# A change to a kernel

A Trainium2 kernel in Tile. Each change is traced through the code before it is run; then its result is given, and at the end why.

## The inputs

From the reference program:

~~~python
kernel_name = 'mk_gnn_resnorm_d1_gnn_r8_42d599'
_drawn_inputs = setup_inputs
def setup_inputs(seed: int=0):
    np.random.seed(seed)
    _w = jnp.asarray
    def _rec_inputs():
        import jax
        import jax.numpy as jnp
        _gk = jax.random.key(seed)
        x = -0.000202 + 1 * jax.random.normal(jax.random.fold_in(_gk, 1), (6250, 128), jnp.float32)
        src = jax.random.randint(jax.random.fold_in(_gk, 2), (100000,), 0, 6250, jnp.int32)
        dst = jnp.minimum((6250 * jax.random.uniform(jax.random.fold_in(_gk, 3), (100000,)) ** 2.0).astype(jnp.int32), 49999)
        _o = jnp.argsort(dst, stable=True)
        src = src[_o]
        dst = dst[_o]
        return (x, src, dst)
    x, src, dst = _rec_inputs()
    def _L0_gnn_setup():
        import jax, jax.numpy as jnp
        import numpy as np
        N_NODES = 6250
        N_EDGES = 100000
        NODE_DIM = 128
        HIDDEN = 256
        def _glorot(key, shape):
            fan_in, fan_out = (shape[0], shape[1])
            lim = np.sqrt(6.0 / (fan_in + fan_out)).astype(np.float32)
            return jax.random.uniform(key, shape, jnp.float32, -lim, lim)
        key = jax.random.key(seed)
        ks = jax.random.split(key, 12)
        node_features = jax.random.normal(ks[0], (N_NODES, NODE_DIM), jnp.float32)
        edge_index = jax.random.randint(ks[1], (2, N_EDGES), 0, N_NODES, jnp.int64)
        return {'node_features': node_features, 'edge_index': edge_index, 'Wm1': _glorot(ks[2], (2 * NODE_DIM, HIDDEN)), 'bm1': jnp.zeros((HIDDEN,), jnp.float32), 'Wm2': _glorot(ks[3], (HIDDEN, HIDDEN)), 'bm2': jnp.zeros((HIDDEN,), jnp.float32), 'Wm3': _glorot(ks[4], (HIDDEN, NODE_DIM)), 'bm3': jnp.zeros((NODE_DIM,), jnp.float32), 'Wn1': _glorot(ks[5], (2 * NODE_DIM, HIDDEN)), 'bn1': jnp.zeros((HIDDEN,), jnp.float32), 'Wn2': _glorot(ks[6], (HIDDEN, NODE_DIM)), 'bn2': jnp.zeros((NODE_DIM,), jnp.float32)}
    _L0_gnn_all = _L0_gnn_setup()
    _L0_gnn_in = {k: v for k, v in _L0_gnn_all.items() if k in ('Wm1', 'bm1', 'Wm2', 'bm2', 'Wm3', 'bm3', 'Wn1', 'bn1', 'Wn2', 'bn2')}
    del _L0_gnn_all
    return {'x': x, 'src': src, 'dst': dst, 'L0_gnn_Wm1': _L0_gnn_in['Wm1'], 'L0_gnn_bm1': _L0_gnn_in['bm1'], 'L0_gnn_Wm2': _L0_gnn_in['Wm2'], 'L0_gnn_bm2': _L0_gnn_in['bm2'], 'L0_gnn_Wm3': _L0_gnn_in['Wm3'], 'L0_gnn_bm3': _L0_gnn_in['bm3'], 'L0_gnn_Wn1': _L0_gnn_in['Wn1'], 'L0_gnn_bn1': _L0_gnn_in['bn1'], 'L0_gnn_Wn2': _L0_gnn_in['Wn2'], 'L0_gnn_bn2': _L0_gnn_in['bn2']}
def setup_inputs(seed=0):
    import zlib
    import numpy as np
    out = dict(_drawn_inputs(seed))
    spreads = {'L0_gnn_bm1': (0.0, 0.79),
     'L0_gnn_bm2': (0.0, 0.382),
     'L0_gnn_bm3': (0.0, 0.382),
     'L0_gnn_bn1': (0.0, 0.1),
     'L0_gnn_bn2': (0.0, 0.1)}
    factors = {}
    for name, (base, spread) in spreads.items():
        noise = np.random.default_rng([zlib.crc32(name.encode()), seed]).standard_normal(out[name].shape)
        drawn = base * np.exp(spread * noise) if base else spread * noise
        out[name] = jnp.asarray(drawn.astype(out[name].dtype))
    for name, factor in factors.items():
        out[name] = (out[name] * factor).astype(out[name].dtype)
    return out
~~~

## The kernel

This version passes the check below.

~~~python
from contextlib import ExitStack
import concourse.bass as bass
import concourse.tile as tile
from concourse import mybir
from concourse.bass import ds
from concourse.masks import make_identity
from concourse._compat import with_exitstack
F32 = mybir.dt.float32
BF16 = mybir.dt.bfloat16
I32 = mybir.dt.int32
AF = mybir.ActivationFunctionType
ALU = mybir.AluOpType
AX = mybir.AxisListType
ENG = mybir.EngineType
PSUM = bass.MemoryType.PSUM
DRAM = bass.MemoryType.DRAM
P = 128
EPS = 1e-5
NONE = 16384
WN = 32
WB = 21
@with_exitstack
def kernel_body(
    ctx: ExitStack,
    tc: tile.TileContext,
    x: bass.AP,
    src: bass.AP,
    dst: bass.AP,
    wm1: bass.AP,
    bm1: bass.AP,
    wm2: bass.AP,
    bm2: bass.AP,
    wm3: bass.AP,
    bm3: bass.AP,
    wn1: bass.AP,
    bn1: bass.AP,
    wn2: bass.AP,
    bn2: bass.AP,
    out: bass.AP,
):
    nc = tc.nc
    N, D = x.shape
    E = src.shape[0]
    H = wm1.shape[1]
    HC = H // P
    GT = 4
    GE = GT * P
    NG = -(-E // GE)
    NGF = E // GE
    LAST = E - NGF * GE
    LT = -(-LAST // P)
    NT = -(-N // P)
    NTF = N // P
    NPAD = NT * P
    NQ = 2 * WN
    R = NG // 2
    assert D == P and HC == 2 and NG == NGF + 1 and NG == 2 * R and R <= P
    assert LT == 2 and N < NONE and GT * WN == P
    assert N - 1 + WB + 1 <= NPAD and 3 * WB + 1 == NQ
    const = ctx.enter_context(tc.tile_pool(name="const", bufs=1))
    dram = ctx.enter_context(tc.tile_pool(name="dram", bufs=1, space=DRAM))
    srcT = const.tile([P, NG, GT], I32, name="srcT")
    dloc = const.tile([P, NG, GT], F32, name="dloc")
    pbase = const.tile([P, NG, 2], F32, name="pbase")
    tilei = const.tile([1, NG * GT], I32, name="tilei")
    morei = const.tile([1, NG], I32, name="morei")
    groups_i = const.tile([1, 1], I32, name="groups_i")
    x_sb = const.tile([P, NT, D], F32, name="x_sb")
    xT = const.tile([P, NT * P], F32, name="xT")
    acc = const.tile([P, HC + 1, NPAD], F32, name="acc")
    atab = dram.tile([NT * P, H], F32, name="atab")
    btab = dram.tile([NPAD, 3, H], BF16, name="btab")
    rtab = dram.tile([NT * P], F32, name="rtab")
    ident = const.tile([P, P], F32, name="ident")
    make_identity(nc, ident)
    ones = const.tile([P, P], F32, name="ones")
    nc.vector.memset(ones, 1.0)
    iota_n = const.tile([P, 1, WN], F32, name="iota_n")
    nc.gpsimd.iota(iota_n, pattern=[[0, 1], [1, WN]], base=0, channel_multiplier=0,
                   allow_small_or_imprecise_dtypes=True)
    nc.vector.memset(iota_n[:, :, WB:], 4.0 * NONE)
    p_i = const.tile([P, 1], I32, name="p_i")
    for h in range(2):
        nc.gpsimd.iota(p_i[h * NQ:(h + 1) * NQ, :], pattern=[[0, 1]], base=0, channel_multiplier=1)
    nc.vector.tensor_scalar(p_i, p_i, 43.0, None, op0=ALU.mult)
    nc.vector.tensor_scalar(p_i, p_i, 7, None, op0=ALU.logical_shift_right)
    iota_p = const.tile([P, 1], F32, name="iota_p")
    past = const.tile([P, 1], F32, name="past")
    nc.vector.tensor_copy(iota_p, p_i)
    nc.vector.tensor_scalar(past, iota_p, float(WB), 4.0 * NONE, op0=ALU.is_ge, op1=ALU.mult)
    nc.vector.tensor_add(iota_p, iota_p, past)
    eps = const.tile([P, 1], F32, name="eps")
    nc.vector.memset(eps, EPS)
    def load_rows(eng, t, edges):
        row = 2 * GE
        full = E // row // 16 * 16
        eng.dma_start(t[:full, :], edges[: full * row].rearrange("(r e) -> r e", e=row))
        for r in range(full, R):
            n = min(row, E - r * row)
            eng.dma_start(t[r:r + 1, :n], edges[r * row:r * row + n].rearrange("(r e) -> r e", r=1))
    w1 = const.tile([P, 2, H], F32, name="w1")
    w2 = const.tile([P, HC, H], F32, name="w2")
    w3 = const.tile([P, HC, D], F32, name="w3")
    b1 = const.tile([P, HC], F32, name="b1")
    b2 = const.tile([P, HC], F32, name="b2")
    nb2 = const.tile([P, 1, H], F32, name="nb2")
    b3 = const.tile([P, 1], F32, name="b3")
    b23 = const.tile([P, 1], F32, name="b23")
    bu1 = const.tile([P, HC], F32, name="bu1")
    bu2 = const.tile([P, 1, D], F32, name="bu2")
    edge = ExitStack()
    ld = edge.enter_context(tc.tile_pool(name="ld", bufs=4, side="right"))
    with tc.tile_pool(name="prep", bufs=1) as prep, tc.tile_pool(
        name="brow", bufs=5
    ) as brow, tc.tile_pool(name="pp", bufs=4, space=PSUM) as pp, tc.tile_pool(
        name="pb", bufs=3, space=PSUM
    ) as pb:
        src_i = prep.tile([R, 2 * GE], I32, name="src_i")
        dst_i = prep.tile([R, 2 * GE], I32, name="dst_i", tag="dst_i")
        tail = E // (2 * GE) // 16 * 16
        nc.vector.memset(src_i[tail:, :], 0)
        nc.vector.memset(dst_i[tail:, :], NONE)
        with tc.high_priority():
            nc.scalar.dma_start(w1, wm1.rearrange("(k p) h -> p k h", p=P))
            load_rows(nc.scalar, dst_i, dst)
            load_rows(nc.gpsimd, src_i, src)
            with nc.allow_non_contiguous_dma(reason="a bias, one value a partition"):
                nc.gpsimd.dma_start(b1, bm1.rearrange("(c p) -> p c", p=P))
                nc.gpsimd.dma_start(b2, bm2.rearrange("(c p) -> p c", p=P))
                nc.gpsimd.dma_start(b3, bm3.rearrange("(c p) -> p c", p=P))
                nc.gpsimd.dma_start(bu1, bn1.rearrange("(c p) -> p c", p=P))
            nc.gpsimd.dma_start(nb2[:, 0, :], bm2.rearrange("(o h) -> o h", o=1).to_broadcast([P, H]))
            nc.gpsimd.dma_start(bu2[:, 0, :], bn2.rearrange("(o h) -> o h", o=1).to_broadcast([P, D]))
            t = 0
            for n in (2, 2, 4, 8, 8, 8, 8, 8):
                n = min(n, NTF - t)
                nc.sync.dma_start(
                    x_sb[:, t:t + n, :],
                    x[t * P:(t + n) * P, :].rearrange("(t p) d -> p t d", p=P),
                )
                t += n
            assert t == NTF
            nc.sync.dma_start(x_sb[:N - NTF * P, NTF, :], x[NTF * P:, :])
        nc.sync.dma_start(w2, wm2.rearrange("(k p) h -> p k h", p=P))
        nc.sync.dma_start(w3, wm3.rearrange("(k p) h -> p k h", p=P))
        nc.vector.memset(xT[:, N:], 0.0)
        PIECE = NPAD // 8
        for c in range(HC + 1):
            for k in range(8):
                nc.gpsimd.memset(acc[:, c, k * PIECE:(k + 1) * PIECE], 0.0)
        dst_f = prep.tile([R, 2, GE], F32, name="dst_f")
        nc.vector.tensor_copy(dst_f.rearrange("r s e -> r (s e)"), dst_i)
        RT = 2 * GT
        RW = RT + 2
        lm = prep.tile([R, RW, 1], F32, name="lm")
        least = lm[:, :RT, 0]
        most = prep.tile([R, RT], F32, name="most")
        real = prep.tile([R, 2, GE], F32, name="real", tag="dst_i")
        nc.vector.tensor_reduce(least, dst_f.rearrange("r s (j e) -> r (s j) e", j=GT), AX.X, ALU.min)
        nc.vector.tensor_scalar_min(least, least, float(N - 1))
        nc.vector.scalar_tensor_tensor(real, dst_f, float(N), dst_f, op0=ALU.is_lt, op1=ALU.mult)
        nc.vector.tensor_reduce(most, real.rearrange("r s (j e) -> r (s j) e", j=GT), AX.X, ALU.max)
        src_f = prep.tile([R, 2, GT, P], F32, name="src_f", tag="dst_i")
        for s in range(2):
            nc.vector.tensor_copy(src_f[:, s].rearrange("r u (h e) -> r u h e", h=2),
                                  src_i[:, s * GE:(s + 1) * GE].rearrange("r (h u e) -> r u h e", h=2, u=GT))
        span_i = prep.tile([R, RT], I32, name="span_i")
        nc.vector.tensor_tensor(most, most, least, op=ALU.max)
        nc.vector.tensor_sub(most, most, least)
        nc.vector.tensor_scalar(span_i, most, 5.0, 0.0, op0=ALU.subtract, op1=ALU.max)
        nc.vector.tensor_scalar(span_i, span_i, 4, None, op0=ALU.logical_shift_right)
        more = prep.tile([R, RT], F32, name="more")
        nc.vector.tensor_copy(more, span_i)
        nc.vector.tensor_reduce(lm[:, RT:, 0], more.rearrange("r (s j) -> r s j", s=2), AX.X, ALU.max)
        order = ExitStack()
        order.enter_context(tc.manual_schedule(engines={ENG.PE}))
        FIRST = 12
        def products(t0, m, k):
            pbt = pb.tile([P, 2, H], F32, name="pbt")
            for a in range(m):
                nc.tensor.matmul(pbt[:, a, :], xT[:, (t0 + a) * P:(t0 + a + 1) * P], w1[:, k, :],
                                 start=True, stop=True)
            return pbt
        def a_table(t0):
            m = min(2, NT - t0)
            pbt = products(t0, m, 0)
            bt = brow.tile([P, 2 * 3 * H], BF16, name="bt")
            rows = bt[:, :2 * 2 * H].bitcast(F32).rearrange("p (t h) -> p t h", t=2)
            if t0 >= FIRST and t0 // 2 % 3:
                nc.vector.tensor_copy(rows[:, :m], pbt[:, :m])
            else:
                nc.scalar.copy(rows[:, :m], pbt[:, :m])
            nc.sync.dma_start(atab[t0 * P:(t0 + m) * P, :].rearrange("(t p) h -> p t h", p=P), rows[:, :m])
        def b_table(t0):
            m = min(2, NT - t0)
            pbt = products(t0, m, 1)
            bt = brow.tile([P, 2 * 3 * H], BF16, name="bt").rearrange("p (t c h) -> p t c h", t=2, c=3)
            rest = brow.tile([P, 2, H], F32, name="rest", bufs=2)
            nc.scalar.copy(bt[:, :m, 0], pbt[:, :m])
            nc.vector.tensor_sub(rest[:, :m], pbt[:, :m], bt[:, :m, 0])
            nc.scalar.copy(bt[:, :m, 1], rest[:, :m])
            nc.vector.tensor_sub(bt[:, :m, 2], rest[:, :m], bt[:, :m, 1])
            nc.scalar.dma_start(btab[t0 * P:(t0 + m) * P].rearrange("(t p) c h -> p t c h", p=P), bt[:, :m])
        def turn(t0):
            m = min(4, NT - t0)
            pt = pp.tile([P, 4, P], F32, name="pt", tag="pp")
            for i in range(m):
                n = min(P, N - (t0 + i) * P)
                nc.tensor.transpose(pt[:, i, :n], x_sb[:n, t0 + i, :], ident[:n, :n])
            w = min(m * P, N - t0 * P)
            nc.scalar.copy(xT[:, t0 * P:t0 * P + w], pt.rearrange("p i n -> p (i n)")[:, :w])
        def a_rows(t0):
            if t0 + 4 < NT:
                turn(t0 + 4)
            for t in range(t0, min(t0 + 4, NT), 2):
                a_table(t)
        turn(0)
        for t0 in range(0, FIRST, 4):
            a_rows(t0)
        def spread_out(k, n):
            diag = prep.tile([R, GT, R], F32, name="diag", bufs=2)
            nc.vector.tensor_tensor(diag[:, :n], ident[:R, :R].rearrange("p (o r) -> p o r", o=1).to_broadcast([R, n, R]),
                                    lm[:, k:k + n].to_broadcast([R, n, R]), op=ALU.mult)
            spread = pp.tile([P, GT, R], F32, name="spread", tag="pp")
            nc.tensor.matmul(spread[:, :n], ones[:R, :], diag[:, :n], start=True, stop=True)
            return spread[:, :n]
        base = prep.tile([P, R, RT], F32, name="base")
        for k in range(2):
            spread = spread_out(k * GT, GT)
            nc.vector.tensor_copy(base[:, :, k * GT:(k + 1) * GT], spread.rearrange("p w r -> p r w"))
        nc.vector.tensor_copy(tilei, base[0:1].rearrange("p r w -> p (r w)"))
        for h in range(2):
            half = slice(h * 2 * WN, (h + 1) * 2 * WN)
            for k in range(2):
                nc.vector.tensor_scalar(pbase[half, :, k].rearrange("p (r s) -> p r s", s=2),
                                        base[half, :, 2 * h + k::GT], iota_p[half], None, op0=ALU.add)
        spread = spread_out(RT, 2)
        more_w = prep.tile([1, NG], F32, name="more_w")
        nc.vector.tensor_copy(more_w.rearrange("p (r w) -> p r w", w=2), spread[0:1].rearrange("p w r -> p r w"))
        nc.vector.tensor_copy(morei, more_w)
        most_more = prep.tile([1, 1], F32, name="most_more")
        nc.vector.tensor_reduce(most_more, more_w[:, :NGF], AX.X, ALU.max)
        nc.vector.tensor_scalar(groups_i, most_more, 1.0, float(NGF), op0=ALU.min, op1=ALU.mult)
        for s in range(2):
            ps = pp.tile([P, GT, R], F32, name="ps", tag="pp")
            pd = pp.tile([P, GT, R], F32, name="pd", tag="pp")
            for j in range(GT):
                nc.tensor.transpose(pd[:, j, :], dst_f[:, s, j * P:(j + 1) * P], ident[:R, :R])
                nc.tensor.transpose(ps[:, j, :], src_f[:, s, j, :], ident[:R, :R])
            nc.vector.tensor_copy(
                srcT.rearrange("p (r s) j -> p s j r", s=2)[:, s], ps)
            nc.vector.tensor_sub(
                dloc.rearrange("p (r s) j -> p s j r", s=2)[:, s], pd,
                base[:, :, s * GT:(s + 1) * GT].rearrange("p r j -> p j r"))
        for t0 in range(FIRST, NT, 4):
            a_rows(t0)
        pb3 = pp.tile([P, 1], F32, name="pb3", tag="pp")
        for c in range(HC):
            nc.tensor.matmul(pb3, w3[:, c, :], b2[:, c:c + 1], start=(c == 0), stop=(c == HC - 1))
        nc.vector.tensor_add(b23, b3, pb3)
        nc.vector.tensor_scalar(nb2, nb2, -1.0, None, op0=ALU.mult)
        for t0 in range(0, NT, 2):
            b_table(t0)
    dst_row = dst.rearrange("(o e) -> o e", o=1)
    late = ctx.enter_context(tc.tile_pool(name="late", bufs=1))
    wu1 = w1
    wu2 = late.tile([P, HC, D], F32, name="wu2")
    nc.sync.dma_start(wu1, wn1.rearrange("(k p) h -> p k h", p=P))
    nc.sync.dma_start(wu2, wn2.rearrange("(k p) h -> p k h", p=P))
    with edge, tc.tile_pool(name="wk", bufs=2) as wk, tc.tile_pool(
        name="p1", bufs=4, space=PSUM
    ) as p1, tc.tile_pool(name="p2", bufs=2, space=PSUM) as p2, tc.tile_pool(
        name="pa", bufs=2, space=PSUM
    ) as pa:
        NH2 = 4
        h2s = [wk.tile([P, GT, H + 1], F32, name=f"h2_{i}", bufs=1) for i in range(NH2)]
        for t in h2s:
            nc.vector.memset(t[:, :, H:], 1.0)
        def fetch(idx, nt, firsts):
            ag = ld.tile([P, GT, H], F32, name="ag", bufs=4)
            for j in range(GT):
                nc.gpsimd.indirect_dma_start(
                    out=ag[:, j, :], out_offset=None, in_=atab[:, :],
                    in_offset=bass.IndirectOffsetOnAxis(ap=idx[:, j:j + 1], axis=0))
            bw = ld.tile([P, 2, H], BF16, name="bw", bufs=4)
            for j, first in enumerate(firsts):
                terms = btab[ds(first, WB + 1)].rearrange("n c h -> (n c) h")
                nc.sync.dma_start(bw[j // 2 * NQ:(j // 2 + 1) * NQ, j % 2, :], terms[:NQ])
            return ag, bw
        def destinations(g, ng):
            db = ld.tile([P, 2, 2 * P], I32, name="db", bufs=2)
            for h in range(2):
                edges = dst_row[:, ds(g * GE, ng * GE)].rearrange("o (s e) -> o s e", s=ng)
                edges = edges[:, :, h * 2 * P:(h + 1) * 2 * P]
                nc.scalar.dma_start(db[h * NQ:(h + 1) * NQ, :ng, :], edges.to_broadcast([NQ, ng, 2 * P]))
            return [db[:, k, :] for k in range(ng)]
        def last_destinations():
            db = ld.tile([P, 2, 2 * P], I32, name="db", bufs=2)
            nc.vector.memset(db, NONE)
            nc.scalar.dma_start(db[:NQ, 0, :LAST], dst_row[:, NGF * GE:].to_broadcast([NQ, LAST]))
            return [db[:, 0, :]]
        def hot(db, pb_cols, dl, nt):
            n = nt * WN
            oht = wk.tile([P, 2, P], BF16, name="oht", bufs=4)
            for k in range(2):
                nc.vector.tensor_scalar(oht[:n, k, :], db[:n, k * P:(k + 1) * P], pb_cols[:n, k:k + 1], None,
                                        op0=ALU.is_equal)
            oh = wk.tile([P, GT, WN], F32, name="oh", bufs=6)
            nc.vector.tensor_tensor(oh[:, :nt, :], iota_n.to_broadcast([P, nt, WN]),
                                    dl.rearrange("p (j o) -> p j o", o=1).to_broadcast([P, nt, WN]),
                                    op=ALU.is_equal)
            return oht, oh
        halves = [slice(h * NQ, (h + 1) * NQ) for h in range(2)]
        def first_layer(groups):
            phs = [[p1.tile([P, HC, 2 * P], F32, name="ph") for _ in range(nt // 2)] for _, _, _, nt in groups]
            for (ag, bw, oht, nt), ph in zip(groups, phs):
                for c in range(HC):
                    for u in range(GT):
                        for h in range(nt // 2):
                            nc.tensor.matmul(ph[h][:, c, u * NQ:(u + 1) * NQ], ag[halves[h], u, c * P:(c + 1) * P],
                                             ident[halves[h], halves[h]], is_transpose=True,
                                             start=(c == 0 and u == 0), stop=False, skip_group_check=True)
            h1s = []
            for (ag, bw, oht, nt), ph in zip(groups, phs):
                for c in range(HC):
                    for k in range(2):
                        for h in range(nt // 2):
                            nc.tensor.matmul(ph[h][:, c, k * P:(k + 1) * P], bw[halves[h], k, c * P:(c + 1) * P],
                                             oht[halves[h], k, :], start=False, stop=True, skip_group_check=True)
                h1 = wk.tile([P, HC, GE], F32, name="h1", bufs=4)
                for c in range(HC):
                    for h in range(nt // 2):
                        nc.scalar.activation(h1[:, c, h * 2 * P:(h + 1) * 2 * P], ph[h][:, c, :], AF.Relu,
                                             bias=b1[:, c:c + 1])
                h1s.append(h1)
            return h1s
        def second_layer(h1, h2, nt):
            for j0 in range(0, nt, 2):
                ph2 = p2.tile([P, 2, H], F32, name="ph2")
                for a in range(2):
                    for c in range(HC):
                        nc.tensor.matmul(ph2[:, a, :], h1[:, c, (j0 + a) * P:(j0 + a + 1) * P],
                                         w2[:, c, :], start=(c == 0), stop=(c == HC - 1))
                nc.vector.tensor_tensor(h2[:, j0:j0 + 2, :H], ph2, nb2.to_broadcast([P, 2, H]), op=ALU.max)
        def sums(oh, h2, nt):
            n = nt * WN
            pg = pa.tile([P, H + 1], F32, name="pg")
            for j in range(nt):
                nc.tensor.matmul(pg[j * WN:(j + 1) * WN, :], oh[:, j, :], h2[:, j, :],
                                 start=True, stop=True, skip_group_check=True)
            part = wk.tile([P, H + 1], F32, name="part")
            nc.scalar.copy(part[:n, :], pg[:n, :])
            return part
        def add_up(groups):
            pts = [pa.tile([P, 2, HC + 1, NQ], F32, name="pt", tag="pg") for _ in range(2)]
            for a, (part, _, nt) in enumerate(groups):
                for c in range(HC + 1):
                    for h in range(nt // 2):
                        rows = part[halves[h], c * P:(c + 1) * P] if c < HC else part[halves[h], H:].to_broadcast([NQ, P])
                        nc.tensor.matmul(pts[h][:, a, c, :], rows, ident[halves[h], halves[h]], is_transpose=True,
                                         start=True, stop=True, skip_group_check=True)
            for a, (_, firsts, _) in enumerate(groups):
                for j, first in enumerate(firsts()):
                    window = acc[:, :, ds(first, WB)]
                    k = j % 2 * WN
                    nc.vector.tensor_add(window, window, pts[j // 2][:, a, :, k:k + WB])
        def load_bases(ap, n, engine):
            return [nc.values_load(
                ap[:, k:k + 1], engines=(engine,), min_val=0, max_val=N - 1,
                skip_runtime_bounds_check_because="the least of a window's destinations, or that "
                "and further windows, held to the nodes") for k in range(n)]
        x2 = x_sb
        def double(t):
            n = min(P, N - t * P)
            nc.vector.scalar_tensor_tensor(x2[:n, t, :], x_sb[:n, t, :], 2.0, bu2[:n, 0, :],
                                           op0=ALU.mult, op1=ALU.add)
        def bases(g, nt, engine):
            return load_bases(tilei[0:1, g * GT:(g + 1) * GT], nt, engine)
        st = {}
        for i in range(R + 4):
            for t in range(2 * i - 4, 2 * i - 2):
                if 0 <= t < NT:
                    double(t)
            if i < R:
                st[i] = []
                full = min(2, NGF - 2 * i)
                dbs = destinations(2 * i, full)
                if full < 2:
                    dbs += last_destinations()
                for g in (2 * i, 2 * i + 1):
                    nt = GT if g < NGF else LT
                    st[i].append(dict(g=g, nt=nt, got=fetch(srcT[:, g, :], nt, bases(g, nt, ENG.SP)), db=dbs.pop(0)))
            pair = st.get(i - 1, [])
            for s in pair:
                g, nt = s["g"], s["nt"]
                s["oht"], s["oh"] = hot(s["db"], pbase[:, g, :], dloc[:, g, :nt], nt)
            ended = st.pop(i - 4, None)
            if ended:
                add_up([(s["part"], lambda s=s: bases(s["g"], s["nt"], ENG.DVE), s["nt"]) for s in ended])
            if pair:
                for s, h1 in zip(pair, first_layer([(*s.pop("got"), s.pop("oht"), s["nt"]) for s in pair])):
                    s["h1"] = h1
            for s in st.get(i - 3, []):
                s["part"] = sums(s["oh"], s["h2"], s["nt"])
            for s in st.get(i - 2, []):
                s["h2"] = h2s[s["g"] % NH2]
                second_layer(s["h1"], s["h2"], s["nt"])
        assert not st
        order.close()
        def further(g, nt):
            more = nc.values_load(
                morei[0:1, ds(g, 1)], min_val=0, max_val=N // 16,
                skip_runtime_bounds_check_because="the difference of two nodes over 16")
            with tc.For_i(0, more, 1):
                for t, by in ((tilei[0:1, ds(g * GT, GT)], float(WB)), (pbase[:, ds(g, 1), :], float(WB)),
                              (dloc[:, ds(g, 1), :], -float(WB))):
                    nc.vector.tensor_scalar(t, t, by, None, op0=ALU.add)
                idx = wk.tile([P, GT], I32, name="idx")
                nc.vector.tensor_copy(idx, srcT[:, ds(g, 1), :].rearrange("p o j -> p (o j)"))
                pbc = wk.tile([P, 2], F32, name="pbc")
                nc.vector.tensor_copy(pbc, pbase[:, ds(g, 1), :].rearrange("p o k -> p (o k)"))
                dl = wk.tile([P, GT], F32, name="dl")
                nc.vector.tensor_copy(dl, dloc[:, ds(g, 1), :].rearrange("p o j -> p (o j)"))
                ti = wk.tile([1, GT], I32, name="ti")
                nc.vector.tensor_scalar_min(ti, tilei[0:1, ds(g * GT, GT)], float(N - 1))
                ag, bw = fetch(idx, nt, load_bases(ti, nt, ENG.SP))
                db, = destinations(g, 1) if nt == GT else last_destinations()
                oht, oh = hot(db, pbc, dl[:, :nt], nt)
                h1, = first_layer([(ag, bw, oht, nt)])
                second_layer(h1, h2s[0], nt)
                add_up([(sums(oh, h2s[0], nt), lambda: load_bases(ti, nt, ENG.DVE), nt)])
        groups = nc.values_load(
            groups_i[0:1, 0:1], min_val=0, max_val=NGF,
            skip_runtime_bounds_check_because="0 or the number of groups, by its computation")
        with tc.For_i(0, groups, 1) as g:
            further(g, GT)
        further(NGF, LT)
    NB = 4 * P
    with tc.tile_pool(name="nd", bufs=2) as nd, tc.tile_pool(name="nr", bufs=1) as nr, tc.tile_pool(
        name="pm", bufs=2, space=PSUM
    ) as pm, tc.tile_pool(name="pu", bufs=4, space=PSUM) as pu, tc.tile_pool(
        name="po", bufs=2, space=PSUM
    ) as po:
        NC = NT * P // P
        rcol = nr.tile([P, NC], F32, name="rcol")
        nc.sync.dma_start(rcol, acc[0:1, HC, :NT * P].rearrange("o (p n) -> o p n", n=NC))
        nc.vector.tensor_scalar_max(rcol, rcol, 1.0)
        nc.vector.reciprocal(rcol, rcol)
        nc.sync.dma_start(rtab.rearrange("(p n) -> p n", n=NC), rcol)
        rrow = rtab.rearrange("(o n) -> o n", o=1)
        for n0 in range(0, N, NB):
            w = min(NB, N - n0)
            nodes = slice(n0, n0 + w)
            rc = nd.tile([P, NB], F32, name="rc", bufs=4)
            nc.sync.dma_start(rc[:, :w], rrow[:, nodes].to_broadcast([P, w]))
            some = nd.tile([P, NB], F32, name="some")
            nc.vector.tensor_scalar_min(some[:, :w], acc[:, HC, nodes], 1.0)
            mean = nd.tile([P, HC, NB], F32, name="mean")
            for c in range(HC):
                nc.vector.tensor_mul(mean[:, c, :w], acc[:, c, nodes], rc[:, :w])
            puts = []
            for c in range(HC):
                put = pu.tile([P, NB], F32, name="put")
                nc.tensor.matmul(put[:, :w], wu1[:, 0, c * P:(c + 1) * P], xT[:, nodes], start=True, stop=False)
                puts.append(put)
            pmt = pm.tile([P, NB], F32, name="pmt")
            for c in range(HC):
                nc.tensor.matmul(pmt[:, :w], w3[:, c, :], mean[:, c, :w], start=(c == 0), stop=(c == HC - 1))
            agg = some
            nc.vector.scalar_tensor_tensor(agg[:, :w], some[:, :w], b23, pmt[:, :w],
                                           op0=ALU.mult, op1=ALU.add)
            u = nd.tile([P, HC, NB], F32, name="u")
            for c in range(HC):
                nc.tensor.matmul(puts[c][:, :w], wu1[:, 1, c * P:(c + 1) * P], agg[:, :w], start=False, stop=True)
                nc.scalar.activation(u[:, c, :w], puts[c][:, :w], AF.Relu, bias=bu1[:, c:c + 1])
            k = -(-w // P)
            r = min(P, w)
            t0 = n0 // P
            pot = po.tile([P, 4, D], F32, name="pot")
            for i in range(k):
                for c in range(HC):
                    nc.tensor.matmul(pot[:r, i, :], u[:, c, i * P:i * P + r], wu2[:, c, :],
                                     start=(c == 0), stop=(c == HC - 1))
            y = nd.tile([P, 4, D], F32, name="y")
            nc.vector.tensor_add(y[:r, :k, :], x2[:r, t0:t0 + k, :], pot[:r, :k, :])
            st = nd.tile([P, 4, 6], F32, name="st")
            mv = nd.tile([P, 4, 2], F32, name="mv")
            for i in range(k):
                nc.vector.bn_stats(st[:r, i, :], y[:r, i, :])
                nc.vector.bn_aggr(mv[:r, i, :], st[:r, i, :])
            sd = nd.tile([P, 4], F32, name="sd")
            nc.scalar.activation(sd[:r, :k], mv[:r, :k, 1], AF.Sqrt, bias=eps[:r])
            rs = nd.tile([P, 4], F32, name="rs")
            nc.vector.reciprocal(rs[:r, :k], sd[:r, :k])
            sh = nd.tile([P, 4], F32, name="sh")
            nc.vector.scalar_tensor_tensor(sh[:r, :k], mv[:r, :k, 0], -1.0, rs[:r, :k],
                                           op0=ALU.mult, op1=ALU.mult)
            o = nd.tile([P, 4, D], F32, name="o")
            for i in range(k):
                nc.scalar.activation(o[:r, i, :], y[:r, i, :], AF.Identity, bias=sh[:r, i:i + 1],
                                     scale=rs[:r, i:i + 1])
            if r == P:
                nc.sync.dma_start(out[nodes, :].rearrange("(t p) d -> p t d", p=P), o[:, :k, :])
            else:
                nc.sync.dma_start(out[nodes, :], o[:r, 0, :])
_INS = ['x', 'src', 'dst', 'L0_gnn_Wm1', 'L0_gnn_bm1', 'L0_gnn_Wm2', 'L0_gnn_bm2', 'L0_gnn_Wm3',
        'L0_gnn_bm3', 'L0_gnn_Wn1', 'L0_gnn_bn1', 'L0_gnn_Wn2', 'L0_gnn_bn2']
_OUTS = [((6250, 128), 'float32')]
def kernel(**inputs):
    import numpy as _np
    import concourse.bacc as _bacc
    import concourse.tile as _tile
    from concourse import mybir as _mybir
    from concourse.bass_utils import run_bass_kernel_spmd as _run
    nc = _bacc.Bacc("TRN2", target_bir_lowering=False, num_devices=1)
    arrays, args = {}, []
    for name in _INS:
        a = _np.ascontiguousarray(inputs[name])
        arrays[f"in_{name}_dram"] = a
        args.append(nc.dram_tensor(f"in_{name}_dram", a.shape, _mybir.dt.from_np(a.dtype), kind="ExternalInput").ap())
    for i, (shape, dtype) in enumerate(_OUTS):
        dt = _mybir.dt.from_np(_np.dtype(dtype))
        args.append(nc.dram_tensor(f"out_{i}_dram", shape, dt, kind="ExternalOutput").ap())
    with _tile.TileContext(nc) as tc:
        kernel_body(tc, *args)
    r = _run(nc, [arrays], core_ids=[0])
    got = tuple(r.results[0][f"out_{i}_dram"] for i in range(len(_OUTS)))
    return got[0]
~~~

## The check

Each version is built for the chip and then run in the instruction-level simulator with its race detector on. The run must end, and the outputs must be finite and agree with the reference within bounds. A version can fail by a data race, a semaphore race, a deadlock, NaN or inf, wrong values, a read of memory that it has not written, or a refusal by the build. The simulator fills memory that was never written with NaN and refuses most reads of bytes that still belong to an earlier tile. Tile gives a tile its slot at its first write; tiles of one tag take their slots in the order in which the code first writes them, while other ready work may be reordered; a deadlock over slots is found when the kernel is built.

## Change 1, to the kernel above

~~~diff
--- before.py
+++ after.py
@@ -287,29 +287,31 @@
                 terms = btab[ds(first, WB + 1)].rearrange("n c h -> (n c) h")
                 nc.sync.dma_start(bw[j // 2 * NQ:(j // 2 + 1) * NQ, j % 2, :], terms[:NQ])
             return ag, bw
-        def destinations(g, ng):
+        def destinations(g, nts):
             db = ld.tile([P, 2, 2 * P], I32, name="db", bufs=2)
+            ng = nts.count(GT)
+            if ng < len(nts):
+                nc.vector.memset(db[:, ng, :], NONE)
+                nc.scalar.dma_start(db[:NQ, ng, :LAST], dst_row[:, NGF * GE:].to_broadcast([NQ, LAST]))
             for h in range(2):
-                edges = dst_row[:, ds(g * GE, ng * GE)].rearrange("o (s e) -> o s e", s=ng)
-                edges = edges[:, :, h * 2 * P:(h + 1) * 2 * P]
-                nc.scalar.dma_start(db[h * NQ:(h + 1) * NQ, :ng, :], edges.to_broadcast([NQ, ng, 2 * P]))
-            return [db[:, k, :] for k in range(ng)]
-        def last_destinations():
-            db = ld.tile([P, 2, 2 * P], I32, name="db", bufs=2)
-            nc.vector.memset(db, NONE)
-            nc.scalar.dma_start(db[:NQ, 0, :LAST], dst_row[:, NGF * GE:].to_broadcast([NQ, LAST]))
-            return [db[:, 0, :]]
-        def hot(db, pb_cols, dl, nt):
+                if ng:
+                    edges = dst_row[:, ds(g * GE, ng * GE)].rearrange("o (s e) -> o s e", s=ng)
+                    edges = edges[:, :, h * 2 * P:(h + 1) * 2 * P]
+                    nc.scalar.dma_start(db[h * NQ:(h + 1) * NQ, :ng, :], edges.to_broadcast([NQ, ng, 2 * P]))
+            return [db[:, k, :] for k in range(len(nts))]
+        def hot_nodes(db, pb_cols, nt):
             n = nt * WN
             oht = wk.tile([P, 2, P], BF16, name="oht", bufs=4)
             for k in range(2):
                 nc.vector.tensor_scalar(oht[:n, k, :], db[:n, k * P:(k + 1) * P], pb_cols[:n, k:k + 1], None,
                                         op0=ALU.is_equal)
+            return oht
+        def hot_edges(dl, nt):
             oh = wk.tile([P, GT, WN], F32, name="oh", bufs=6)
             nc.vector.tensor_tensor(oh[:, :nt, :], iota_n.to_broadcast([P, nt, WN]),
                                     dl.rearrange("p (j o) -> p j o", o=1).to_broadcast([P, nt, WN]),
                                     op=ALU.is_equal)
-            return oht, oh
+            return oh
         halves = [slice(h * NQ, (h + 1) * NQ) for h in range(2)]
         def first_layer(groups):
             phs = [[p1.tile([P, HC, 2 * P], F32, name="ph") for _ in range(nt // 2)] for _, _, _, nt in groups]
@@ -334,7 +336,8 @@
                                              bias=b1[:, c:c + 1])
                 h1s.append(h1)
             return h1s
-        def second_layer(h1, h2, nt):
+        def second_layer(h1, h2, nt, between=()):
+            between = list(between)
             for j0 in range(0, nt, 2):
                 ph2 = p2.tile([P, 2, H], F32, name="ph2")
                 for a in range(2):
@@ -342,6 +345,10 @@
                         nc.tensor.matmul(ph2[:, a, :], h1[:, c, (j0 + a) * P:(j0 + a + 1) * P],
                                          w2[:, c, :], start=(c == 0), stop=(c == HC - 1))
                 nc.vector.tensor_tensor(h2[:, j0:j0 + 2, :H], ph2, nb2.to_broadcast([P, 2, H]), op=ALU.max)
+                if between:
+                    between.pop(0)()
+            for rest in between:
+                rest()
         def sums(oh, h2, nt):
             n = nt * WN
             pg = pa.tile([P, H + 1], F32, name="pg")
@@ -376,35 +383,45 @@
                                            op0=ALU.mult, op1=ALU.add)
         def bases(g, nt, engine):
             return load_bases(tilei[0:1, g * GT:(g + 1) * GT], nt, engine)
+        def pair_nt(i):
+            return [GT if g < NGF else LT for g in (2 * i, 2 * i + 1)]
+        order.enter_context(tc.manual_schedule(engines={ENG.DVE}))
         st = {}
+        dbs = destinations(0, pair_nt(0))
         for i in range(R + 4):
-            for t in range(2 * i - 4, 2 * i - 2):
-                if 0 <= t < NT:
-                    double(t)
             if i < R:
                 st[i] = []
-                full = min(2, NGF - 2 * i)
-                dbs = destinations(2 * i, full)
-                if full < 2:
-                    dbs += last_destinations()
-                for g in (2 * i, 2 * i + 1):
-                    nt = GT if g < NGF else LT
-                    st[i].append(dict(g=g, nt=nt, got=fetch(srcT[:, g, :], nt, bases(g, nt, ENG.SP)), db=dbs.pop(0)))
-            pair = st.get(i - 1, [])
-            for s in pair:
-                g, nt = s["g"], s["nt"]
-                s["oht"], s["oh"] = hot(s["db"], pbase[:, g, :], dloc[:, g, :nt], nt)
+                for g, nt, db in zip((2 * i, 2 * i + 1), pair_nt(i), dbs):
+                    st[i].append(dict(g=g, nt=nt, db=db, got=fetch(srcT[:, g, :], nt, bases(g, nt, ENG.SP))))
+                if i + 1 < R:
+                    dbs = destinations(2 * i + 2, pair_nt(i + 1))
             ended = st.pop(i - 4, None)
             if ended:
                 add_up([(s["part"], lambda s=s: bases(s["g"], s["nt"], ENG.DVE), s["nt"]) for s in ended])
+            pair = st.get(i - 1, [])
             if pair:
-                for s, h1 in zip(pair, first_layer([(*s.pop("got"), s.pop("oht"), s["nt"]) for s in pair])):
+                groups = [(*s.pop("got"), s.pop("oht"), s["nt"]) for s in pair]
+                for s, h1 in zip(pair, first_layer(groups)):
                     s["h1"] = h1
             for s in st.get(i - 3, []):
                 s["part"] = sums(s["oh"], s["h2"], s["nt"])
-            for s in st.get(i - 2, []):
-                s["h2"] = h2s[s["g"] % NH2]
-                second_layer(s["h1"], s["h2"], s["nt"])
+            def nodes_of(s):
+                s["oht"] = hot_nodes(s["db"], pbase[:, s["g"], :], s["nt"])
+            def edges_of(s):
+                s["oh"] = hot_edges(dloc[:, s["g"], :s["nt"]], s["nt"])
+                t = s["g"] - 2
+                if 0 <= t < NT:
+                    double(t)
+            coming = [lambda f=f, s=s: f(s) for f, s in zip(
+                (nodes_of, nodes_of, edges_of, edges_of), (st[i] + st[i] if i < R else []))]
+            before = st.get(i - 2)
+            if before:
+                for a, s in enumerate(before):
+                    s["h2"] = h2s[s["g"] % NH2]
+                    second_layer(s["h1"], s["h2"], s["nt"], coming[2 * a:2 * a + 2])
+            else:
+                for f in coming:
+                    f()
         assert not st
         order.close()
         def further(g, nt):
@@ -424,8 +441,8 @@
                 ti = wk.tile([1, GT], I32, name="ti")
                 nc.vector.tensor_scalar_min(ti, tilei[0:1, ds(g * GT, GT)], float(N - 1))
                 ag, bw = fetch(idx, nt, load_bases(ti, nt, ENG.SP))
-                db, = destinations(g, 1) if nt == GT else last_destinations()
-                oht, oh = hot(db, pbc, dl[:, :nt], nt)
+                db, = destinations(g, [nt])
+                oht, oh = hot_nodes(db, pbc, nt), hot_edges(dl[:, :nt], nt)
                 h1, = first_layer([(ag, bw, oht, nt)])
                 second_layer(h1, h2s[0], nt)
                 add_up([(sums(oh, h2s[0], nt), lambda: load_bases(ti, nt, ENG.DVE), nt)])
~~~

### Trace

1. Hunks in order.
   - `destinations(g, nts)`: one `db` tile serves a whole pair, tail included; `last_destinations` goes. Tag `db`, 2 slots.
   - `hot` is split into `hot_nodes` (tag `oht`, 4 slots) and `hot_edges` (tag `oh`, 6 slots).
   - `second_layer` gains `between`, callables run after each `ph2` drain.
   - Main loop: a manual schedule for `ENG.DVE`; destinations are fetched one pair ahead; one-hots are made one iteration earlier, inside the second layer of pair i-2; `double` moves to `edges_of`.
   - `further`: new signatures.

2. Constants: NG=196, NGF=195, LAST=100000-99840=160, LT=2, R=98, NT=49. `pair_nt(97)` covers g=194 and g=195, giving [4, 2]; all others give [4, 4]. `nts.count(GT)` is 2, or 1 for pair 97. `further(NGF, LT)` passes [2], so ng=0; `if ng:` skips the zero-length slice.

3. Is every byte of the tail's `db` written? For pair 97, ng=1: `nc.vector.memset(db[:, ng, :], NONE)` fills all 128 partitions and 256 columns of half 1, then the DMA overwrites `[:64, 1, :160]`. The h loop writes `[:64, :1, :]` and `[64:128, :1, :]`. `hot_nodes` reads `db[:n, ...]` with n=64 for nt=2 and n=128 for nt=4. All are covered. The memset and the DMA overlap, but both go through the one tile, so Tile orders them. In `further` with [2], half 0 is filled and half 1 is never read.

4. Do two `db` slots suffice with the fetch moved ahead? Pair 0 is written before the loop, in slot 0. At i=0 pair 1 takes slot 1, then `nodes_of` reads pair 0. At i=1 pair 2 needs slot 0, whose readers ran at i=0. At i=50 pair 51 reuses pair 49's slot, read at i=49. At i=96 pair 97 takes pair 95's slot, read at i=95; its first write is the DVE memset, placed after those reads in DVE's fixed order. At i=97, `i + 1 < R` is false and `dbs` still holds pair 97 for the `zip`. Serial program order never needs a slot whose reader comes later.

5. `oht`: pair i is written in iteration i after `first_layer` of pair i-1 and read at i+1. Two tiles a pair and four slots mean pair i reuses pair i-2, read by `first_layer` at i-1. At i=0 and i=1 `before` is None and `for f in coming: f()` makes the tiles, so `s.pop("oht")` at i=1 finds its key.

6. `oh`: could its longer lifetime overflow six slots? Pair i is written at iteration i and read by `sums` at i+3. In iteration i, `for s in st.get(i - 3, [])` runs before the second-layer block, so pair i reuses pair i-3's slots after those matmuls are issued. Live then are pairs i-2, i-1 and i: exactly six tiles. DVE waits there for the PE's sums of pair i-3, which need `h2` drained on DVE at i-1. That is earlier in both fixed orders, so no cycle forms. Had `sums` come after, this would jam; it does not.

7. PSUM. `ph2` has two slots. Each group writes two; DVE drains each immediately before running one of `between`. PE's third `ph2` of the iteration waits for the first drain, which precedes every inserted callable. `nodes_of` waits for a `db` DMA issued an iteration earlier, and that DMA waits for DVE work of iteration i-2. `edges_of` waits as in step 6. Tag `pg`: `add_up(i-4)` takes two slots, whose DVE adds come before first-layer PE work in program order; `sums(i-3)` takes two more, drained by ACT. The banks stay 4+2+2=8.

8. Other rotations: `ag` and `bw` for pair i reuse pair i-2's slots, read by `first_layer` at i-1. `h1` for pair i-1 reuses pair i-3, read at i-1. `part` (2 slots) is read by `add_up` at i before `sums` rewrites it. `h2s[g % 4]` for pair i-2 overwrites pair i-4, summed at i-1. None moved relative to its reader.

9. Does every callable run exactly once, on the right dict? `st[i] + st[i]` zips to nodes s0, nodes s1, edges s0, edges s1, with `f=f, s=s` binding them. Slices `[0:2]` and `[2:4]` meet nt=4 groups, which pop two each. The only nt=2 group reaches the second layer at i=99, when `coming` is empty. Nothing is dropped.

10. `double`: t=g-2 for g=2..50 gives t=0..48, each once. At t=48 n=106. `x_sb` rows are also read by the transposes of the preparation; Tile tracks that write-after-read. The output stage reads `x2` after all of them.

11. Operands: `hot_nodes` still compares SBUF operands starting at partition 0; `hot_edges` likewise. `pbase[:, g, :]` and `dloc` are modified only in `further`, after the loop, so the earlier reads see base values. `further` passes `dl[:, :nt]`, `pbc` and `[nt]`, in the right positions. No new tile shape or space appears.

12. The nested `tc.manual_schedule(engines={ENG.DVE})` sits inside the PE one and is closed by the same `order.close()`. How a second context combines with the first is not printed. In either reading, the program order of both engines is a valid serial order per steps 4 to 8, and Tile still makes the semaphores. The register loads on DVE in `add_up` precede their adds in the code.

13. Forecast: no failing line found. The riskiest item is the six `oh` slots under a fixed DVE order, closed by `sums` for pair i-3 being issued before `edges_of` for pair i. Residual doubt rests on nesting the two manual schedules and a possible deadlock there. The change is expected to pass.

Verdict before the run: it passes the check (chance of passing: 83 in 100).

### Result

The version passed the check.

## Why change 1 passed

A near version deadlocked:

~~~text
DeadlockException: Deadlock detected!
Tile db_21557 (needed by I-21558, InstMemset from kernel.py::299) is waiting for a slot of tag 'db' (without tag= or offset=, a tile's tag is its name) of pool 'ld' (bufs=2); all of that tag's slots are held by db_21335, db_21554.
Tile pg_21668 (needed by I-21669, InstMatmult from kernel.py::356) is waiting for a slot of tag 'pg' (without tag= or offset=, a tile's tag is its name) of pool 'pa' (bufs=2); all of that tag's slots are held by pt_21560, pt_21561.
If the tiles on a line above must be live at the same time, raise bufs= for their tag or give some of them another tag.
  line 544, in kernel: with _tile.TileContext(nc) as tc:
~~~

From that version to this one (the hunks that bear on the fault; one other is left out):

~~~diff
--- before.py
+++ after.py
@@ -288,16 +288,16 @@
                 nc.sync.dma_start(bw[j // 2 * NQ:(j // 2 + 1) * NQ, j % 2, :], terms[:NQ])
             return ag, bw
-        def destinations(g, ng):
+        def destinations(g, nts):
             db = ld.tile([P, 2, 2 * P], I32, name="db", bufs=2)
+            ng = nts.count(GT)
+            if ng < len(nts):
+                nc.vector.memset(db[:, ng, :], NONE)
+                nc.scalar.dma_start(db[:NQ, ng, :LAST], dst_row[:, NGF * GE:].to_broadcast([NQ, LAST]))
             for h in range(2):
-                edges = dst_row[:, ds(g * GE, ng * GE)].rearrange("o (s e) -> o s e", s=ng)
-                edges = edges[:, :, h * 2 * P:(h + 1) * 2 * P]
-                nc.scalar.dma_start(db[h * NQ:(h + 1) * NQ, :ng, :], edges.to_broadcast([NQ, ng, 2 * P]))
-            return [db[:, k, :] for k in range(ng)]
-        def last_destinations():
-            db = ld.tile([P, 2, 2 * P], I32, name="db", bufs=2)
-            nc.vector.memset(db, NONE)
-            nc.scalar.dma_start(db[:NQ, 0, :LAST], dst_row[:, NGF * GE:].to_broadcast([NQ, LAST]))
-            return [db[:, 0, :]]
+                if ng:
+                    edges = dst_row[:, ds(g * GE, ng * GE)].rearrange("o (s e) -> o s e", s=ng)
+                    edges = edges[:, :, h * 2 * P:(h + 1) * 2 * P]
+                    nc.scalar.dma_start(db[h * NQ:(h + 1) * NQ, :ng, :], edges.to_broadcast([NQ, ng, 2 * P]))
+            return [db[:, k, :] for k in range(len(nts))]
         def hot_nodes(db, pb_cols, nt):
             n = nt * WN
@@ -386,10 +386,7 @@
         def pair_nt(i):
             return [GT if g < NGF else LT for g in (2 * i, 2 * i + 1)]
-        def pair_destinations(i):
-            full = min(2, NGF - 2 * i)
-            return destinations(2 * i, full) + (last_destinations() if full < 2 else [])
         order.enter_context(tc.manual_schedule(engines={ENG.DVE}))
         st = {}
-        dbs = pair_destinations(0)
+        dbs = destinations(0, pair_nt(0))
         for i in range(R + 4):
             if i < R:
@@ -398,5 +395,5 @@
                     st[i].append(dict(g=g, nt=nt, db=db, got=fetch(srcT[:, g, :], nt, bases(g, nt, ENG.SP))))
                 if i + 1 < R:
-                    dbs = pair_destinations(i + 1)
+                    dbs = destinations(2 * i + 2, pair_nt(i + 1))
             ended = st.pop(i - 4, None)
             if ended:
~~~

The weakest place is the destination fetch moved one pair ahead: tag `db` has `bufs=2`, and at i=96 pair 96 is still unread. What holds it is that `destinations` makes a single `db` for the pair. The memset goes into `db[:, ng, :]`, the second half of the same tile, so pair 97 needs only pair 95's slot, read at i=95.

The near version's `pair_destinations` called `destinations` and then `last_destinations` for pair 97: two tiles. The first took pair 95's slot; the second needed pair 96's. From the code, `db_21335` is likely pair 96 and `db_21554` pair 97's full group. The `InstMemset` waiting for that slot is on DVE, whose order is fixed by `manual_schedule(engines={ENG.DVE})`. The `hot_nodes` reads that would free the slot come later in that order, so neither can go. The `pg` line follows: `pt_21560` and `pt_21561` are freed by the window adds of `add_up`, which are also behind the memset.

In the kernel before the change the two-tile fetch also stood ahead of `hot` in the code, but DVE had no manual order, so those reads could go first. The deciding rule is from the code and the message: a write waiting for a slot must not precede, on a fixed-order engine, the reads that free it.

On a chip. No chip run of this version is shown, and a pass in the simulator leaves that open.

The trace in hindsight. Step 4 decided it: it counted one `db` a pair, placed pair 97 in pair 95's slot, and set the DVE memset after that slot's reads. The final step named the six `oh` slots as riskiest; step 6 closes those, and the near run shows `db` was the tag that broke. One aside does not follow from the code: step 6 says that the kernel would jam had `sums` come after the second-layer block, but the `ph2` drains that PE needs for its four products stand ahead of every `edges_of` on DVE, so PE could still reach `sums` and free the `oh` slots. The rest of step 6 stands. Step 12 rested on an unprinted matter, how two nested manual schedules combine; the build of this version settles that the nesting does not deadlock here.

To carry over. When a fetch moves a stage earlier and its engine's order becomes fixed, count the tiles per tag at the odd last trip as well, and check that a write needing a slot does not stand ahead of that slot's last reads on the same engine.
